# A change to a kernel

A Trainium2 kernel in raw Bass. Each change is traced through the code before it is run; then its result is given, and at the end why.

## The inputs

From the reference program:

~~~python
kernel_name = 'mk_decoder_postln_d2_seqx_r8_d598a5'
~~~

The reference program's inputs, by name, type and shape:

~~~text
x: float32 [32, 128, 128]
ctx_1024: float32 [32, 128, 128]
L0_attn_Wq: float32 [128, 128]
L0_attn_bq: float32 [128]
L0_attn_Wk: float32 [128, 128]
L0_attn_bk: float32 [128]
L0_attn_Wv: float32 [128, 128]
L0_attn_bv: float32 [128]
L0_attn_Wo: float32 [128, 128]
L0_attn_bo: float32 [128]
L0_attn_dist_scale: float32 []
L0_attn_W1: float32 [128, 512]
L0_attn_b1: float32 [512]
L0_attn_W2: float32 [512, 128]
L0_attn_b2: float32 [128]
L0_attn_ln1_g: float32 [128]
L0_attn_ln1_b: float32 [128]
L0_attn_ln2_g: float32 [128]
L0_attn_ln2_b: float32 [128]
L0_xattn_Wq: float32 [128, 128]
L0_xattn_bq: float32 [128]
L0_xattn_Wk: float32 [128, 128]
L0_xattn_bk: float32 [128]
L0_xattn_Wv: float32 [128, 128]
L0_xattn_bv: float32 [128]
L0_xattn_Wo: float32 [128, 128]
L0_xattn_bo: float32 [128]
L0_ffn_Wg: float32 [8, 128]
L0_ffn_W1: float32 [8, 256, 128]
L0_ffn_b1: float32 [8, 256]
L0_ffn_W2: float32 [8, 256, 128]
L0_ffn_b2: float32 [8, 256]
L0_ffn_W3: float32 [8, 128, 256]
L0_ffn_b3: float32 [8, 128]
L1_attn_w_qkv: float32 [128, 384]
L1_attn_w_proj: float32 [128, 128]
L1_attn_b_proj: float32 [128]
L1_xattn_Wi: float32 [128, 128]
L1_xattn_bi: float32 [128]
L1_xattn_Wg: float32 [128, 128]
L1_xattn_bg: float32 [128]
L1_xattn_A: float32 [128, 128]
L1_xattn_Bm: float32 [128, 128]
L1_xattn_Wo: float32 [128, 128]
L1_xattn_bo: float32 [128]
L1_xattn_decay: float32 [1, 16, 1]
L1_ffn_switch_w: float32 [128, 8]
L1_ffn_switch_b: float32 [8]
L1_ffn_w1: float32 [8, 128, 512]
L1_ffn_b1: float32 [8, 512]
L1_ffn_w2: float32 [8, 512, 128]
L1_ffn_b2: float32 [8, 128]
~~~

## The kernel

This version passes the check below. Parts that the changes do not touch are left out, as marked.

~~~python
from contextlib import ExitStack
import numpy as np
import concourse.bass as bass
from concourse import mybir
F32 = mybir.dt.float32
BF16 = mybir.dt.bfloat16
I32 = mybir.dt.int32
U32 = mybir.dt.uint32
ACT = mybir.ActivationFunctionType
ALU = mybir.AluOpType
AX = mybir.AxisListType
P = 128
BATCH = 32
SLOTS = 4
TURNS = BATCH // SLOTS
HEADS = 16
DH = P // HEADS
G = 4
VC = 32
SCALE = float(np.float32(1.0) / np.sqrt(np.float32(DH)))
EPS = 1e-5
MASKED = -1e30
WINDOW = 64
# ... lines 24 to 30 left out
class Chain:
    def __init__(self, eng, sem, turn, per_turn):
        self.eng, self.sem, self.turn, self.per_turn, self.count = eng, sem, turn, per_turn, 0
    def mark(self, ins):
        ins.then_inc(self.sem, 1)
        self.count += 1
        return self.sem, self.turn * self.per_turn + self.count
    def wait(self, step):
        self.eng.wait_ge(*step)
    def close(self):
        assert self.count == self.per_turn, f"per_turn should be {self.count}"
LEAD = 8
def give_leads(eng, ctx):
    for sem in ctx.led:
# ... lines 45 to 50 left out
    def sem(self, name, lead=0):
        self.sems.append(self.nc.alloc_semaphore(name))
        if lead:
            self.led.append(self.sems[-1])
        return self.sems[-1]
# ... lines 56 to 60 left out
def bcast(ap, n):
    return ap.unsqueeze(2).to_broadcast([ap.shape[0], ap.shape[1], n])
# ... lines 63 to 76 left out
def load_constants(nc, ctx, d):
    c = dict()
    loads = []
    def sb(name, shape, dt=F32):
        return ctx.enter_context(nc.sbuf_tensor("c_" + name, shape, dt))
    def packed(name, members):
        tile, at = sb(name, [P, sum(n for _, n in members)]), 0
# ... lines 84 to 94 left out
    c["bias0"] = sb("bias0", [P, HEADS, P])
# ... lines 96 to 135 left out
            nc.vector.scalar_tensor_tensor(out=c["bias0"][:], in0=repeat(c["dist"][:], HEADS), scalar=c["nds"][:],
                                           in1=c["bias0"][:], op0=ALU.mult, op1=ALU.add).then_inc(made, 1)
            dve.wait_ge(made, 1)
    return c
def norm_buffers(nc, ctx, tag, c):
    def sb(name, shape):
        return ctx.enter_context(nc.sbuf_tensor(f"{tag}_{name}", shape, F32))
# ... lines 143 to 145 left out
def dve_norm_begin(nc, dve, n, chain, src, src_step, gain=None):
# ... lines 147 to 161 left out
def dve_norm_end(nc, dve, n, chain, index, src, steps, dst, offset=None, free=None, done=None):
    steps = list(steps)
    dve.wait_ge(n["rstd_ready"], index + 1)
    for s in range(SLOTS):
        if free:
            free(s)
        if offset:
            chain.wait(steps[s])
            ins = nc.vector.scalar_tensor_tensor(out=dst[s], in0=src[s], scalar=n["rstd"][:, s:s + 1], in1=offset[s],
                                                 op0=ALU.mult, op1=ALU.add)
        else:
            ins = nc.vector.tensor_scalar(dst[s], src[s], n["mv"][:, s, 0:1], n["rstd"][:, s:s + 1],
                                          ALU.subtract, ALU.mult)
# ... lines 175 to 180 left out
def dve_norm(nc, dve, n, chain, index, src, src_step, dst, affine=None, free=None, done=None):
# ... lines 182 to 186 left out
    nc.gpsimd.tensor_tensor(n["rstd"][:], n["ve"][:], c["minus_half"][:], ALU.pow).then_inc(n["rstd_ready"], 1)
def banks(nc, ctx, tag):
    def by_slot(name):
        return [ctx.enter_context(nc.psum_tensor(f"{tag}_bank_{name}{s}", [P, 512], F32)) for s in range(SLOTS)]
    return dict(x=by_slot("x"), y=by_slot("y"))
LOGITS, COUNTS = 2, 3
def route_buffers(nc, ctx, tag, picks):
    def sb(name, shape, dt=F32):
        return ctx.enter_context(nc.sbuf_tensor(f"{tag}_{name}", shape, dt))
    def sem(name, lead=0):
        return ctx.sem(f"{tag}_{name}", lead)
    return dict(picks=picks, logits=sb("logits", [P, SLOTS, EXPERTS]), top=sb("top", [P, SLOTS, 8]),
                at=sb("at", [P, SLOTS, 8], U32), at_f=sb("at_f", [P, SLOTS, 8]),
# ... lines 200 to 216 left out
        for before in range(s):
# ... lines 218 to 222 left out
def dve_route(nc, dve, r, c, chain, turn, bank, gate_bias, kept):
# ... lines 224 to 231 left out
    else:
        step = chain.mark(nc.vector.tensor_tensor(r["logits"][:], logits, repeat(gate_bias[:], SLOTS), ALU.add))
# ... lines 234 to 244 left out
    for q in range(picks):
        step = chain.mark(nc.vector.tensor_tensor(r["hot"][q][:], repeat(c["iota8"][:], SLOTS),
# ... lines 247 to 265 left out
    step = chain.mark(nc.vector.tensor_tensor(r["place"][:], counts[:, 0:SLOTS, :], repeat(taken[:], SLOTS), ALU.add))
    chain.wait(step)
    after = chain.mark(nc.vector.tensor_tensor(taken[:], counts[:, SLOTS, :], taken[:], ALU.add))
# ... lines 269 to 281 left out
def pool_scatter(nc, pool, r, c, turn, src, dst):
    pool.wait_ge(r["rows_ready"], LEAD + turn + 1)
    stand_alone(pool, c)
    for s in range(SLOTS):
        for q in range(r["picks"]):
            nc.gpsimd.indirect_dma_start(out=dst, out_offset=bass.IndirectOffsetOnAxis(ap=r["row_u"][:, s, q:q + 1], axis=0),
                                         in_=src[s][:], in_offset=None).then_inc(r["scattered"][s], 16)
# ... lines 289 to 292 left out
def ring(nc, ctx, name, shape, n, dt=F32):
    return [ctx.enter_context(nc.sbuf_tensor(f"{name}_{k}", shape, dt)) for k in range(n)]
SHIFT = 4
FRAME = 2 * G
def at(tick, offset, count=BATCH):
    n, rest = divmod(tick - offset, FRAME)
    return n if rest == 0 and 0 <= n < count else None
# ... lines 300 to 302 left out
def unit_at(tick):
    frame, place = divmod(tick, FRAME)
    n = frame - SHIFT * (place // G)
    return (place // G, n, place % G) if 0 <= n < BATCH else None
ENCODE_TICKS = range(-10, FRAME * (BATCH + SHIFT) + 48)
UNIT_NUMBER = {tick: k for k, tick in enumerate(t for t in ENCODE_TICKS if unit_at(t))}
def turns(uses):
    return {use: k for k, use in enumerate(uses)}
VEC_TURNS = turns([("bias", 0)] + [use for tick in ENCODE_TICKS for use in (
# ... lines 312 to 318 stand in the diff
        def sem(name, lead=0):
            return ctx.sem("e_" + name, lead)
        def tiles(name, shape, n=2):
            return ring(nc, ctx, "e_" + name, shape, n)
        def bank(name):
            return ctx.enter_context(nc.psum_tensor(f"e_bank_{name}", [P, 512], F32))
        quad = ctx.enter_context(nc.psum_tensor("e_bank_scores", [P, G, 512], F32))
        turned_bank, mix_bank, vec_bank, act_bank = bank("turned"), bank("mix"), bank("vec"), bank("act")
        r = route_buffers(nc, ctx, "e", 2)
        kept = keep["route0"]
        xin, cin, xc = tiles("x_in", [P, P], 4), tiles("ctx_in", [P, P], 4), tiles("xT_ctxT", [P, 2 * P], 6)
        x_bo, x_ln2b, x1_b2, x2_bo = (tiles("x_bo", [P, P], 4), tiles("x_ln2b", [P, P], 5), tiles("x1_b2", [P, P], 3),
                                      tiles("x2_bo", [P, P], 4))
        qkk, q1 = tiles("q_k_k", [P, 3, P], 6), tiles("q1", [P, P])
        k_place = [tiles("k0_by_place", [P, G, P]), tiles("k1_by_place", [P, G, P])]
        va = [tiles("values0", [P, HEADS, VC], 3), tiles("values1", [P, HEADS, VC], 3)]
        nmax, sc, pr, pt = (tiles("neg_max", [P, G], 4), tiles("scores", [P, G, P], 4), tiles("probs", [P, G, P], 3),
                            tiles("probs_t", [P, G * P]))
        ot, rs, mix, mixT = tiles("mix_t", [P, G * P]), tiles("rsum", [P, HEADS]), tiles("mix", [P, P]), tiles("mixT", [P, P])
        sub1, sub2, sub3, sub4 = tiles("sub1", [P, P]), tiles("sub2", [P, P]), tiles("sub3", [P, P]), tiles("sub4", [P, P])
        x1, x1T, hid = tiles("x1", [P, P]), tiles("x1T", [P, P]), tiles("hidden", [P, FF1])
        x2, x3, xT23 = tiles("x2", [P, P]), tiles("x3", [P, P], 10), tiles("x2T_x3T", [P, 2, P], 7)
        stats, mv = tiles("stats", [P, 6], 8), tiles("mean_var", [P, 2], 8)
        ve, rstd = tiles("var_eps", [P, 1], 8), tiles("rstd", [P, 1], 8)
        bvT, bo = ctx.enter_context(nc.sbuf_tensor("e_bvT", [P, 2, P], F32)), ctx.enter_context(nc.sbuf_tensor("e_bo", [P, 2, P], F32))
        bias3 = ctx.enter_context(nc.sbuf_tensor("e_bias3", [P, 3], F32))
        x_loaded = [sem(f"x_loaded{k}") for k in range(4)]
        ctx_saved, x3_saved = [sem(f"ctx_saved{k}") for k in range(6)], [sem(f"x3_saved{k}") for k in range(10)]
        vec_written, vec_read, act_written, act_read = sem("vec_written"), sem("vec_read"), sem("act_written"), sem("act_read")
        x_summed, x1_b2_ready, x2_bo_ready, k0_ready, k1_ready = (
            sem("x_summed"), sem("x1_b2_ready"), sem("x2_bo_ready"), sem("k0_ready"), sem("k1_ready"))
# ... lines 350 to 356 stand in the diff
        @block.sync
        def _(sp):
            give_leads(sp, ctx)
            def load(n):
                if n >= 4:
                    sp.wait_ge(act_written, ACT_TURNS["x", n - 4] + 1)
                    sp.wait_ge(x_summed, n - 3)
                sp.dma_start(xin[n % 4][:], dram_tile(d["x"], n)).then_inc(x_loaded[n % 4], 16)
                sp.dma_start(cin[n % 4][:], dram_tile(d["ctx"], n)).then_inc(x_loaded[n % 4], 16)
            for n in range(4):
                load(n)
            sp.wait_ge(act_written, ACT_TURNS["x", 0] + 1)
            load_experts(sp, keep, experts0, d, ("m_wgv", "m_wd", "m_bgv", "m_bd"))
            for tick in ENCODE_TICKS:
                if (n := at(tick, -8)) is not None:
                    sp.wait_ge(act_read, ACT_TURNS["x", n] + 1)
                    sp.dma_start(dram_tile(scr["ctxT"], n), xc[n % 6][:, P:2 * P]).then_inc(ctx_saved[n % 6], 16)
                    if n + 4 < BATCH:
                        load(n + 4)
                if (n := at(tick, 51)) is not None:
                    sp.wait_ge(x3_ready, n + 1)
# ... lines 378 to 383 left out
        def _(pool):
            def power(kind, n):
                slot = 2 * kind + n % 2
                pool.wait_ge(var_ready[kind], n + 1)
                nc.gpsimd.tensor_tensor(rstd[slot][:], ve[slot][:], c["minus_half"][:, 0:1], ALU.pow).then_inc(rstd_ready[kind], 1)
            def by_place(att, n):
                nc.gpsimd.tensor_tensor(k_place[att][n % 2][:], repeat(qkk[n % 6][:, 1 + att, :], G), bcast(c["mask_q"][:], P), ALU.mult)\
                    .then_inc((k0_ready, k1_ready)[att], 1)
            for tick in ENCODE_TICKS:
                if (n := at(tick, -8)) is not None:
                    pool.wait_ge(x_loaded[n % 4], (n // 4) * 32 + 32)
                    if n == 0:
                        pool.wait_ge(vec_read, 1)
                    if n >= 4:
                        pool.wait_ge(vec_read, VEC_TURNS["wo0", n - 4] + 1)
                    nc.gpsimd.tensor_tensor(x_bo[n % 4][:], xin[n % 4][:], bo[:, 0, :], ALU.add)
                    if n >= 5:
                        pool.wait_ge(var_ready[2], n - 4)
                    nc.gpsimd.tensor_tensor(x_ln2b[n % 5][:], xin[n % 4][:], c["ln2_b"][:], ALU.add).then_inc(x_summed, 1)
                if (n := at(tick, -6)) is not None:
                    pool.wait_ge(vec_read, VEC_TURNS["qk", n] + 1)
                    if n >= 2:
                        pool.wait_ge(scores_done, UNIT_NUMBER[8 * n - 16] // G + 1)
                    by_place(0, n)
                if (n := at(tick, 26)) is not None:
                    pool.wait_ge(x2_ready, n + 1)
# ... lines 410 to 418 stand in the diff
                    nc.gpsimd.tensor_tensor(x1_b2[n % 3][:], x1[n % 2][:], c["a_b2"][:], ALU.add).then_inc(x1_b2_ready, 1)
                if (n := at(tick, 28)) is not None:
# ... lines 421 to 431 stand in the diff
                if (n := group_at(tick, 80)) is not None:
                    pool_scattered(pool, r, n // SLOTS)
        @block.tensor
        def _(pe):
            def turn(k):
                pe.wait_ge(probs_ready, k + 1)
                if k:
                    pe.wait_ge(probs_t_ready, k)
# ... lines 440 to 442 left out
            def weigh(att, n, g, k):
                pe.wait_ge(probs_t_ready, k + 1)
                if g == 0:
                    pe.wait_ge(act_read, ACT_TURNS["q1v1" if att else "v0", n] + 1)
                    if k:
                        pe.wait_ge(mix_copied, k // G)
                for j in range(G):
                    last = nc.tensor.matmul(mix_bank[32 * j:32 * j + VC, g * P:(g + 1) * P], lhsT=va[att][n % 3][:, G * g + j, :],
                                            rhs=pt[k % 2][:, j * P:(j + 1) * P], start=True, stop=True)
                last.then_inc(mixed, 1)
            def window(k, g):
                if k >= G:
                    pe.wait_ge(bank_read, k - G + g + 1)
                nc.tensor.matmul(quad[:, g, :], lhsT=c["ident_bf"][:], rhs=repeat(c["window_bf"][:], G), start=True, stop=False)
            def scores(att, n, k):
                if att:
                    pe.wait_ge(k1_ready, n + 1)
                    pe.wait_ge(act_read, ACT_TURNS["q1v1", n] + 1)
                else:
                    pe.wait_ge(k0_ready, n + 1)
                    if k:
                        pe.wait_ge(bank_read, k)
                for g in range(G):
                    rows = slice(32 * g, 32 * g + 32)
                    q = q1[n % 2][rows, :] if att else qkk[n % 6][rows, 0, :]
                    last = nc.tensor.matmul(quad[:, g, :], lhsT=q, rhs=k_place[att][n % 2][rows, :, :].rearrange("p j u -> p (j u)"),
                                            start=not att, stop=True)
                last.then_inc(scores_done, 1)
            def vec_free(name, n):
                pe.wait_ge(vec_read, VEC_TURNS[name, n])
            def act_free(name, n):
                pe.wait_ge(act_read, ACT_TURNS[name, n])
            nc.tensor.transpose(act_bank[:, 0:P], c["a_bv"][:], c["ident"][:])
            nc.tensor.transpose(act_bank[:, P:2 * P], c["x_bv"][:], c["ident"][:]).then_inc(act_written, 1)
            pe.wait_ge(act_read, 1)
            nc.tensor.matmul(vec_bank[:, 0:P], lhsT=bvT[:, 0, :], rhs=c["a_wo"][:], start=True, stop=True)
            nc.tensor.matmul(vec_bank[:, P:2 * P], lhsT=bvT[:, 1, :], rhs=c["x_wo"][:], start=True, stop=True).then_inc(vec_written, 1)
            pe.wait_ge(buffers_set, 2)
            for tick in ENCODE_TICKS:
                place = tick % FRAME
                if place % G == 1 and unit_at(tick - 2):
                    weigh(*unit_at(tick - 2), UNIT_NUMBER[tick - 2])
                if unit_at(tick - 1):
# ... lines 486 to 496 stand in the diff
                    pe.wait_ge(act_read, ACT_TURNS["x", n] + 1)
                    vec_free("qk", n)
                    nc.tensor.matmul(vec_bank[:, 0:P], lhsT=c["a_wq"][:], rhs=xc[n % 6][:, 0:P], start=True, stop=True)
# ... lines 500 to 527 stand in the diff
                        pe.wait_ge(x2_ready, n + 1)
                        last = nc.tensor.transpose(act_bank[:, 0:P], x2[n % 2][:], c["ident"][:])
                    if n >= 3:
                        pe.wait_ge(x3_ready, n - 2)
                        last = nc.tensor.transpose(act_bank[:, P:2 * P], x3[(n - 3) % 10][:], c["ident"][:])
                    last.then_inc(act_written, 1)
                if (n := at(tick, 43)) is not None:
                    pe.wait_ge(mix_copied, UNIT_NUMBER[8 * n + 36] // G + 1)
                    vec_free("back1", n)
                    for k in range(G):
                        last = nc.tensor.transpose(vec_bank[:, k * P:(k + 1) * P], ot[1][:, k * P:(k + 1) * P], c["ident"][:])
                    last.then_inc(vec_written, 1)
                if (n := at(tick, 20)) is not None:
                    pe.wait_ge(act_read, ACT_TURNS["hidden", n] + 1)
                    vec_free("w2", n)
                    for k in range(FF1 // P):
                        last = nc.tensor.matmul(vec_bank[:, 0:P], lhsT=hid[n % 2][:, k * P:(k + 1) * P], rhs=c["a_w2"][:, k, :],
                                                start=k == 0, stop=k == FF1 // P - 1)
                    last.then_inc(vec_written, 1)
                if (n := at(tick, 28)) is not None:
                    pe.wait_ge(act_read, ACT_TURNS["x2x3", n] + 1)
                    nc.tensor.matmul(act_bank[:, 0:P], lhsT=c["x_wq"][:], rhs=xT23[n % 7][:, 0, :], start=True, stop=True)
                    nc.tensor.matmul(act_bank[:, P:2 * P], lhsT=xc[n % 6][:, P:2 * P], rhs=c["x_wv"][:], start=True, stop=True)\
                        .then_inc(act_written, 1)
                if (n := group_at(tick, 61)) is not None:
                    pe.wait_ge(act_read, ACT_TURNS["x2x3", n + 3] + 1)
# ... lines 554 to 557 left out
                    last.then_inc(vec_written, 1)
# ... lines 559 to 578 left out
                if (n := at(tick, 46)) is not None:
                    pe.wait_ge(act_read, ACT_TURNS["mix1", n] + 1)
                    vec_free("wo1", n)
                    nc.tensor.matmul(vec_bank[:, 0:P], lhsT=mixT[1][:], rhs=c["x_wo"][:], start=True, stop=True)\
                        .then_inc(vec_written, 1)
                if (n := at(tick, 15)) is not None:
                    pe.wait_ge(x1_ready, n + 1)
                    act_free("x1", n)
                    nc.tensor.transpose(act_bank[:, 0:P], x1[n % 2][:], c["ident"][:]).then_inc(act_written, 1)
                if (n := at(tick, 7)) is not None:
                    pe.wait_ge(mix_copied, UNIT_NUMBER[8 * n] // G + 1)
# ... lines 590 to 592 left out
                    last.then_inc(vec_written, 1)
        @block.scalar
        def _(act):
            def read(name, n):
                act.wait_ge(act_written, ACT_TURNS[name, n] + 1)
            read("bias", 0)
            nc.scalar.activation(bvT[:].rearrange("p a t -> p (a t)"), act_bank[:, 0:2 * P], ACT.Copy).then_inc(act_read, 1)
            act.wait_ge(buffers_set, 2)
            for tick in ENCODE_TICKS:
                for att, offset in ((0, 6), (1, 42)):
                    if (n := at(tick, offset)) is not None:
                        act.wait_ge(mixed, UNIT_NUMBER[tick - 6] + G)
                        nc.scalar.activation(ot[att][:], mix_bank[:], ACT.Copy).then_inc(mix_copied, 1)
                if unit_at(tick):
                    k = UNIT_NUMBER[tick]
                    if unit_at(tick)[0]:
                        act.wait_ge(bank_read, k + 1)
                        nc.scalar.activation(pr[k % 3][:], sc[k % 4][:], ACT.Exp).then_inc(probs_ready, 1)
                    else:
                        act.wait_ge(max_ready, k + 1)
                        for j in range(G):
# ... lines 614 to 627 stand in the diff
                                                    bias=c["a_b1"][:, k:k + 1])
                    last.then_inc(act_read, 1)
                if (n := at(tick, 28, BATCH + 3)) is not None:
                    read("x2x3", n)
                    both = slice(0 if n < BATCH else 1, 2 if n >= 3 else 1)
                    nc.scalar.activation(xT23[n % 7][:, both, :], act_bank[:, 0:2 * P].rearrange("p (a t) -> p a t", t=P)[:, both, :],
                                         ACT.Copy).then_inc(act_read, 1)
                if (n := at(tick, 29)) is not None:
                    read("q1v1", n)
                    nc.scalar.activation(q1[n % 2][:], act_bank[:, 0:P], ACT.Identity, bias=c["x_bq"][:])
                    nc.scalar.activation(va[1][n % 3][:, :, 0:DH], act_bank[:, P:2 * P].rearrange("p (h d) -> p h d", d=DH), ACT.Copy)\
                        .then_inc(act_read, 1)
                if (n := at(tick, 46)) is not None:
                    read("mix1", n)
                    nc.scalar.activation(mixT[1][:], act_bank[:, 0:P], ACT.Copy).then_inc(act_read, 1)
                if (n := at(tick, -9)) is not None:
                    read("x", n)
                    if n >= 6:
                        act.wait_ge(ctx_saved[n % 6], n // 6 * 16)
                    nc.scalar.activation(xc[n % 6][:], act_bank[:, 0:2 * P], ACT.Copy).then_inc(act_read, 1)
                if (n := at(tick, 16)) is not None:
                    read("x1", n)
                    nc.scalar.activation(x1T[n % 2][:], act_bank[:, 0:P], ACT.Copy).then_inc(act_read, 1)
                if unit_at(tick - 1):
                    k = UNIT_NUMBER[tick - 1]
# ... lines 653 to 657 left out
        def _(dve):
# ... lines 659 to 662 left out
            nc.vector.tensor_copy(kept["taken"][:], c["row_base"][:])
            for k, name in enumerate(("a_bq", "a_bk", "x_bk")):
                nc.vector.tensor_copy(bias3[:, k:k + 1], c[name][:])
            dve.wait_ge(buffers_set, 1)
            for k in range(3):
                nc.vector.memset(va[0][k][:, :, DH:DH + 1], 1.0)
                last = nc.vector.memset(va[1][k][:, :, DH:DH + 1], 1.0)
            last.then_inc(buffers_set, 1)
            dve.wait_ge(buffers_set, 2)
# ... lines 672 to 695 stand in the diff
            def of_turn(big, i, q):
                return big[:, i * SLOTS:(i + 1) * SLOTS, q:q + 1].rearrange("p n o -> p (n o)")
            def picked(n):
                i, wide = n // SLOTS, [P, SLOTS, EXPERTS]
                read("logits", n)
                if i:
                    dve.wait_ge(r["ex_ready"], i)
                nc.vector.tensor_copy(r["logits"][:], vec_bank[:, 0:SLOTS * EXPERTS].rearrange("p (s e) -> p s e", e=EXPERTS))\
                    .then_inc(vec_read, 1)
                dve.wait_ge(vec_read, VEC_TURNS["logits", n] + 1)
                stand_alone(dve, c)
                steps = [chain.mark(nc.vector.max(r["top"][:, s, :], r["logits"][:, s, :])) for s in range(SLOTS)]
                for s in range(SLOTS):
                    chain.wait(steps[s])
                    stand_alone(dve, c)
                    step = chain.mark(nc.vector.max_index(r["at"][:, s, :], r["top"][:, s, :], r["logits"][:, s, :]))
                nc.vector.tensor_tensor(r["gap"][:], r["top"][:], r["top"][:, :, 0:1].to_broadcast(wide), ALU.subtract)\
                    .then_inc(r["gap_ready"], 1)
                chain.wait(step)
                chain.wait(chain.mark(nc.vector.tensor_copy(r["at_f"][:], r["at"][:])))
                for q in range(2):
                    step = chain.mark(nc.vector.tensor_tensor(r["hot"][q][:], repeat(c["iota8"][:], SLOTS),
                                                              r["at_f"][:, :, q:q + 1].to_broadcast(wide), ALU.is_equal))
                chain.wait(step)
                nc.vector.tensor_tensor(r["any"][:], r["hot"][0][:], r["hot"][1][:], ALU.add).then_inc(r["hot_ready"], 1)
            def placed(n):
                i, taken = n // SLOTS, kept["taken"]
                dve.wait_ge(r["ex_ready"], i + 1)
                den = chain.mark(nc.vector.tensor_scalar_add(r["den"][:], r["ex"][:, :, 1], 1.0))
                read("counts", n)
                counts = vec_bank[:, 0:(SLOTS + 1) * EXPERTS].rearrange("p (s e) -> p s e", e=EXPERTS)
                place = chain.mark(nc.vector.tensor_tensor(r["place"][:], counts[:, 0:SLOTS, :], repeat(taken[:], SLOTS), ALU.add))
                chain.wait(den)
                den = chain.mark(nc.vector.reciprocal(r["den"][:], r["den"][:]))
                chain.wait(place)
                nc.vector.tensor_tensor(taken[:], counts[:, SLOTS, :], taken[:], ALU.add).then_inc(vec_read, 1)
                steps = [chain.mark(nc.vector.tensor_tensor(r["put"][q][:], r["hot"][q][:], r["place"][:], ALU.mult)) for q in range(2)]
                chain.wait(den)
                stand_alone(dve, c)
                nc.vector.tensor_copy(of_turn(kept["weights"], i, 0), r["den"][:])
                nc.vector.tensor_tensor(of_turn(kept["weights"], i, 1), r["den"][:], r["ex"][:, :, 1], ALU.mult)
                for q in range(2):
                    chain.wait(steps[q])
                    step = chain.mark(nc.vector.reduce_sum(of_turn(kept["rows"], i, q), r["put"][q][:], AX.X))
                chain.wait(step)
# ... lines 741 to 747 stand in the diff
            for tick in ENCODE_TICKS:
                if unit_at(tick):
                    (att, n, g), k = unit_at(tick), UNIT_NUMBER[tick]
                    bank = quad[:, g, :].rearrange("p (j u) -> p j u", j=G)
                    dve.wait_ge(scores_done, k // G + 1)
                    if k >= 4:
# ... lines 754 to 800 stand in the diff
                if (n := group_at(tick, 62)) is not None:
# ... lines 802 to 817 stand in the diff
            return ctx.enter_context(nc.sbuf_tensor(f"{tag}_{name}", shape, dt))
        def sem(name, lead=0):
            return ctx.sem(f"{tag}_{name}", lead)
        tiles, picks = kept["tiles"], kept["picks"]
        need_f, need_i, need = sb("need_f", [P, EXPERTS]), sb("need_i", [P, EXPERTS], I32), sb("need", [P, EXPERTS])
        pad_f, pad = sb("pad_f", [P, EXPERTS]), sb("pad", [P, EXPERTS], U32)
        end, last = sb("end", [P, EXPERTS]), sb("last", [P, 1])
        tile, past = sb("tile", [P, tiles]), sb("past", [P, tiles, EXPERTS])
        weighed, expert, first = sb("weighed", [P, tiles, EXPERTS]), sb("expert", [P, tiles]), sb("first", [P, tiles])
# ... lines 827 to 880 left out
def expert_buffers(nc, ctx, tag, down):
    def sb(name, shape):
        return ctx.enter_context(nc.sbuf_tensor(name + tag, shape, F32))
# ... lines 884 to 891 left out
def phase_experts(nc, c, keep, kept, e, tag, gated, sorted_rows, out_rows, loaded):
    with Phase(nc) as ctx:
        def sb(name, shape, dt=F32):
            return [ctx.enter_context(nc.sbuf_tensor(f"{tag}_{name}{s}", shape, dt)) for s in range(SLOTS)]
        def sem(name, lead=0):
            return ctx.sem(f"{tag}_{name}", lead)
        wide = [ctx.enter_context(nc.psum_tensor(f"{tag}_wide{s}", [P, FF1], F32)) for s in range(SLOTS)]
        turned_rows, sums = ([ctx.enter_context(nc.psum_tensor(f"{tag}_{name}{s}", [P, 512], F32)) for s in range(2)]
                             for name in ("turned_rows", "sums"))
        hidden = FF0 if gated else FF1
# ... lines 902 to 1057 left out
def gather_buffers(nc, ctx, tag, picks, sets=1):
    def sb(name, shape, dt=F32):
        return [ctx.enter_context(nc.sbuf_tensor(f"{tag}_{name}{h}", shape, dt)) for h in range(sets)]
# ... lines 1061 to 1065 left out
def pool_gather(nc, pool, g, c, kept, turn, src, h=0):
# ... lines 1067 to 1079 left out
def phase_decode(nc, c, d, keep, scr, xT_all, experts1):
    with Phase(nc) as ctx:
        def sem(name):
            return ctx.sem("d_" + name)
        def tiles(name, shape, n=2):
            return ring(nc, ctx, "d_" + name, shape, n)
        def bank(name):
            return ctx.enter_context(nc.psum_tensor(f"d_bank_{name}", [P, 512], F32))
        route = keep["route0"]
        quad = ctx.enter_context(nc.psum_tensor("d_bank_scores", [P, G, 512], F32))
        turned_bank, mix_bank, vec_bank, act_bank = bank("turned"), bank("mix"), bank("vec"), bank("act")
        y = [tiles("first", [P, P], 4), tiles("second", [P, P], 4)]
        x3, sub4, x4, x4T, x4_bo = (tiles("x3", [P, P], 4), tiles("sub4", [P, P]), tiles("x4", [P, P]), tiles("x4T", [P, P]),
                                    tiles("x4_bo", [P, P], 7))
        halves, qk, k_place, va = (tiles("halves", [P, G, P]), tiles("q_k_rotated", [P, 2, P]), tiles("k_by_place", [P, G, P]),
                                   tiles("values", [P, HEADS, VC], 4))
        nmax, sc, pr, pt = (tiles("neg_max", [P, G], 4), tiles("scores", [P, G, P], 4), tiles("probs", [P, G, P], 3),
                            tiles("probs_t", [P, G * P]))
        ot, rs, mix, mixT = tiles("mix_t", [P, G * P]), tiles("rsum", [P, HEADS]), tiles("mix", [P, P]), tiles("mixT", [P, P])
        sub5, x5 = tiles("sub5", [P, P]), tiles("x5", [P, P])
        stats, mv = tiles("stats", [P, 6], 4), tiles("mean_var", [P, 2], 8)
        ve, rstd = tiles("var_eps", [P, 1], 8), tiles("rstd", [P, 1], 8)
# ... lines 1102 to 1109 left out
        mix_copied, mix_back, rsum_ready, mix_scaled, mix_turned, mixT_ready, attn_done = (
# ... lines 1111 to 1166 left out
        def _(pe):
            def mask(b, g):
                nc.tensor.matmul(quad[:, g, :], lhsT=c["ident_bf"][:], rhs=repeat(c["causal_bf"][:], G), start=True, stop=False)
            def scores(b):
                pe.wait_ge(k_ready, b + 1)
                for g in range(G):
                    rows = slice(32 * g, 32 * g + 32)
                    last = nc.tensor.matmul(quad[:, g, :], lhsT=qk[b % 2][rows, 0, :],
                                            rhs=k_place[b % 2][rows, :, :].rearrange("p j u -> p (j u)"), start=False, stop=True)
                last.then_inc(scores_done, 1)
# ... lines 1177 to 1295 left out
        def _(dve):
# ... lines 1297 to 1304 left out
            for tick in TICKS:
                if 0 <= tick < UNITS_ALL:
                    b, g = divmod(tick, G)
                    dve.wait_ge(scores_done, b + 1)
                    bank = quad[:, g, :].rearrange("p (j u) -> p j u", j=G)
# ... lines 1310 to 1390 left out
def phase_recurrent(nc, c, d, scr, xT_all, states):
    with Phase(nc) as ctx:
        def sb(name, shape, dt=F32):
            return ctx.enter_context(nc.sbuf_tensor("n_" + name, shape, dt))
        def sem(name, lead=0):
            return ctx.sem("n_" + name, lead)
# ... lines 1397 to 1559 left out
def phase_project(nc, c, d, scr, keep, xT_all, states):
    with Phase(nc) as ctx:
        def sb(name, shape, dt=F32):
            return ctx.enter_context(nc.sbuf_tensor(f"p_{name}", shape, dt))
        def sem(name, lead=0):
            return ctx.sem("p_" + name, lead)
        out_bank, sub_bank, x6_bank, logits_bank, counts_bank = (
            ctx.enter_context(nc.psum_tensor(f"p_bank_{name}", [P, 512], F32)) for name in ("out", "sub", "x6", "logits", "counts"))
# ... lines 1568 to 1579 left out
        def slot(bank, s):
# ... lines 1581 to 1656 left out
        def _(dve):
            sub_all = [slot(sub_bank, s) for s in range(SLOTS)]
            def sums(i, chain):
                dve.wait_ge(out_done, i + 1)
                nc.vector.scalar_tensor_tensor(out=subT[:], in0=out_bank[:].rearrange("p (s t) -> p s t", t=P), scalar=bo[:],
                                               in1=xT_all[:, bass.ds(i * SLOTS, SLOTS), :], op0=ALU.add, op1=ALU.add)\
                    .then_inc(subT_ready, 1)
                return dve_norm_begin(nc, dve, nrm, chain, sub_all, [(sub_done, i + 1)] * SLOTS)
# ... lines 1665 to 1687 left out
def phase_finish(nc, c, keep, scr, out):
    with Phase(nc) as ctx:
        def sb(name, shape, dt=F32):
            return [ctx.enter_context(nc.sbuf_tensor(f"f_{name}{s}", shape, dt)) for s in range(SLOTS)]
        def sem(name, lead=0):
            return ctx.sem("f_" + name, lead)
# ... lines 1694 to 1698 left out
        joined, x7_ready, dve_step = sem("joined"), sem("x7_ready", LEAD), sem("dve_step")
# ... lines 1700 to 1755 left out
def lay_out(inputs):
# ... lines 1757 to 1765 left out
    out = dict(
# ... lines 1767 to 1770 left out
        window=np.where(np.abs(t[:, None] - t[None, :]) <= WINDOW, 0.0, MASKED).astype(np.float32),
# ... lines 1772 to 1783 left out
        ln1_g=f["L0_attn_ln1_g"], ln1_b=f["L0_attn_ln1_b"], ln2_g=f["L0_attn_ln2_g"], ln2_b=f["L0_attn_ln2_b"],
        x_wq=con(f["L0_xattn_Wq"].T), x_wk=con(f["L0_xattn_Wk"].T), x_wv=con(f["L0_xattn_Wv"].T),
        x_wo=con(f["L0_xattn_Wo"].T), x_bq=f["L0_xattn_bq"], x_bk=f["L0_xattn_bk"], x_bv=f["L0_xattn_bv"],
        x_bo=f["L0_xattn_bo"], gate0=con(f["L0_ffn_Wg"].T),
# ... lines 1788 to 1808 left out
    out.update(matrices=matrices, rows=rows)
    return {k: con(v) for k, v in out.items()}
def keep_buffers(nc, ctx):
    def sb(name, shape, dt=F32):
        return ctx.enter_context(nc.sbuf_tensor("keep_" + name, shape, dt))
# ... lines 1814 to 1858 left out
~~~

## The check

Each version is built for the chip and then run in the instruction-level simulator with its race detector on. The run must end, and the outputs must be finite and agree with the reference within bounds. A version can fail by a data race, a semaphore race, a deadlock, NaN or inf, wrong values, a read of memory that it has not written, or a refusal by the build. The simulator fills memory that was never written with NaN and refuses most reads of bytes that still belong to an earlier tile. The race detector takes semaphore waits and drains, with what follows from them, as order. Queue order serves between TensorE's matmuls and transposes, except in the row-tile case below; on another engine it does not order a compute instruction's write after an earlier compute instruction's read, whatever the distance. It also counts as data races, when nothing orders them, two engines on one PSUM bank and 32-partition quadrant, reads included; two matmuls from different row tiles of one tiling mode into one bank and quadrant; and two Pool instructions in which different Q7 cores both read or both write the same 16 partitions, the cores being counted from each operand's start partition. A wait on an engine's compute instruction covers its earlier compute instructions. Most reads of SBUF or PSUM bytes last written under another tensor's name are refused, padding included.

## Change 1, to the kernel above

~~~diff
--- before.py
+++ after.py
@@ -312,7 +312,7 @@
     ("qk", at(tick, -8)), ("wo0", at(tick, 10)), ("back1", at(tick, 43)), ("w2", at(tick, 20)), ("logits", group_at(tick, 61)),
     ("counts", group_at(tick, 69)), ("wo1", at(tick, 46)), ("back0", at(tick, 7))) if use[1] is not None])
 ACT_TURNS = turns([("bias", 0)] + [use for tick in ENCODE_TICKS for use in (
-    ("v0", at(tick, -8)), ("mix0", at(tick, 9)), ("hidden", at(tick, 18)), ("x2x3", at(tick, 27, BATCH + 3)), ("q1v1", at(tick, 28)),
+    ("mix0", at(tick, 8)), ("hidden", at(tick, 17)), ("v0", at(tick, -6)), ("x2x3", at(tick, 27, BATCH + 3)), ("q1v1", at(tick, 28)),
     ("mix1", at(tick, 45)), ("x", at(tick, -10)), ("x1", at(tick, 15))) if use[1] is not None])
 def phase_encode(nc, c, d, scr, keep, experts0):
     with Phase(nc) as ctx:
@@ -350,7 +350,8 @@
         scores_done, max_ready, bank_read, probs_ready, probs_turned, probs_t_ready, mixed, mix_copied = (
             sem("scores_done"), sem("max_ready"), sem("bank_read"), sem("probs_ready"), sem("probs_turned"),
             sem("probs_t_ready"), sem("mixed"), sem("mix_copied"))
-        rsum_ready, x1_ready, x2_ready, x3_ready = sem("rsum_ready"), sem("x1_ready"), sem("x2_ready"), sem("x3_ready")
+        rsum_ready, x1_ready, x2_ready, x3_ready = ([sem("rsum0_ready"), sem("rsum1_ready")], sem("x1_ready"), sem("x2_ready"),
+                                                    sem("x3_ready"))
         var_ready, rstd_ready = [sem(f"var{k}_ready") for k in range(4)], [sem(f"rstd{k}_ready") for k in range(4)]
         links, buffers_set = sem("links"), sem("buffers_set")
         block = ctx.enter_context(nc.Block())
@@ -410,9 +411,9 @@
                     if n >= 4:
                         pool.wait_ge(vec_read, VEC_TURNS["wo1", n - 4] + 1)
                     nc.gpsimd.tensor_tensor(x2_bo[n % 4][:], x2[n % 2][:], bo[:, 1, :], ALU.add).then_inc(x2_bo_ready, 1)
-                if (n := at(tick, 11)) is not None:
+                if (n := at(tick, 12)) is not None:
                     power(0, n)
-                if (n := at(tick, 13)) is not None:
+                if (n := at(tick, 14)) is not None:
                     pool.wait_ge(x1_ready, n + 1)
                     if n >= 3:
                         pool.wait_ge(vec_read, VEC_TURNS["w2", n - 3] + 1)
@@ -421,11 +422,11 @@
                     if n >= 2:
                         pool.wait_ge(scores_done, UNIT_NUMBER[8 * n + 20] // G + 1)
                     by_place(1, n)
-                if (n := at(tick, 21)) is not None:
+                if (n := at(tick, 23)) is not None:
                     power(1, n)
-                if (n := at(tick, 47)) is not None:
+                if (n := at(tick, 48)) is not None:
                     power(3, n)
-                if (n := at(tick, 23)) is not None:
+                if (n := at(tick, 25)) is not None:
                     power(2, n)
                 if (n := group_at(tick, 71)) is not None:
                     pool_scatter(nc, pool, r, c, n // SLOTS, [x3[(n - 3 + s) % 10] for s in range(SLOTS)], scr["sorted0"])
@@ -486,11 +487,6 @@
                     turn(UNIT_NUMBER[tick - 1])
                 if place % G != 1 and unit_at(tick - 2):
                     weigh(*unit_at(tick - 2), UNIT_NUMBER[tick - 2])
-                if place == 3 and unit_at(tick + 1):
-                    k = UNIT_NUMBER[tick + 1]
-                    window(k, 2)
-                    window(k, 3)
-                    scores(1, unit_at(tick + 1)[1], k)
                 if place == 7 and unit_at(tick + 1):
                     scores(0, unit_at(tick + 1)[1], UNIT_NUMBER[tick + 1])
                 if (n := at(tick, -8)) is not None:
@@ -500,28 +496,31 @@
                     nc.tensor.matmul(vec_bank[:, P:2 * P], lhsT=c["a_wk"][:], rhs=xc[n % 6][:, 0:P], start=True, stop=True)
                     nc.tensor.matmul(vec_bank[:, 2 * P:3 * P], lhsT=c["x_wk"][:], rhs=xc[n % 6][:, P:2 * P], start=True, stop=True)\
                         .then_inc(vec_written, 1)
-                    act_free("v0", n)
-                    nc.tensor.matmul(act_bank[:, 0:P], lhsT=xc[n % 6][:, 0:P], rhs=c["a_wv"][:], start=True, stop=True)\
-                        .then_inc(act_written, 1)
-                if (n := at(tick, 9)) is not None:
+                if (n := at(tick, 8)) is not None:
                     pe.wait_ge(vec_read, VEC_TURNS["back0", n] + 1)
                     act_free("mix0", n)
                     nc.tensor.transpose(act_bank[:, 0:P], mix[0][:], c["ident"][:]).then_inc(act_written, 1)
-                if (n := at(tick, 10)) is not None:
-                    pe.wait_ge(act_read, ACT_TURNS["mix0", n] + 1)
-                    vec_free("wo0", n)
-                    nc.tensor.matmul(vec_bank[:, 0:P], lhsT=mixT[0][:], rhs=c["a_wo"][:], start=True, stop=True)\
-                        .then_inc(vec_written, 1)
-                if (n := at(tick, 18)) is not None:
+                if (n := at(tick, 17)) is not None:
                     pe.wait_ge(act_read, ACT_TURNS["x1", n] + 1)
                     act_free("hidden", n)
                     for k in range(FF1 // P):
                         last = nc.tensor.matmul(act_bank[:, k * P:(k + 1) * P], lhsT=c["a_w1"][:, k * P:(k + 1) * P],
                                                 rhs=x1T[n % 2][:], start=True, stop=True)
                     last.then_inc(act_written, 1)
+                if (n := at(tick, 10)) is not None:
+                    pe.wait_ge(act_read, ACT_TURNS["mix0", n] + 1)
+                    vec_free("wo0", n)
+                    nc.tensor.matmul(vec_bank[:, 0:P], lhsT=mixT[0][:], rhs=c["a_wo"][:], start=True, stop=True)\
+                        .then_inc(vec_written, 1)
                 if place == 2 and unit_at(tick + 2):
-                    window(UNIT_NUMBER[tick + 2], 0)
-                    window(UNIT_NUMBER[tick + 2], 1)
+                    k = UNIT_NUMBER[tick + 2]
+                    for g in range(G):
+                        window(k, g)
+                    scores(1, unit_at(tick + 2)[1], k)
+                if (n := at(tick, -6)) is not None:
+                    act_free("v0", n)
+                    nc.tensor.matmul(act_bank[:, 0:P], lhsT=xc[n % 6][:, 0:P], rhs=c["a_wv"][:], start=True, stop=True)\
+                        .then_inc(act_written, 1)
                 if (n := at(tick, 27, BATCH + 3)) is not None:
                     act_free("x2x3", n)
                     if n < BATCH:
@@ -614,14 +613,14 @@
                             last = nc.scalar.activation(pr[k % 3][:, j, :], sc[k % 4][:, j, :], ACT.Exp, bias=nmax[k % 4][:, j:j + 1],
                                                         scale=1.0)
                         last.then_inc(probs_ready, 1)
-                if (n := at(tick, -7)) is not None:
+                if (n := at(tick, -5)) is not None:
                     read("v0", n)
                     nc.scalar.activation(va[0][n % 3][:, :, 0:DH], act_bank[:, 0:P].rearrange("p (h d) -> p h d", d=DH), ACT.Copy)\
                         .then_inc(act_read, 1)
-                if (n := at(tick, 10)) is not None:
+                if (n := at(tick, 9)) is not None:
                     read("mix0", n)
                     nc.scalar.activation(mixT[0][:], act_bank[:, 0:P], ACT.Copy).then_inc(act_read, 1)
-                if (n := at(tick, 19)) is not None:
+                if (n := at(tick, 18)) is not None:
                     read("hidden", n)
                     for k in range(FF1 // P):
                         last = nc.scalar.activation(hid[n % 2][:, k * P:(k + 1) * P], act_bank[:, k * P:(k + 1) * P], ACT.Relu,
@@ -672,24 +671,27 @@
             chain = Chain(dve, links, 0, 0)
             def read(name, n):
                 dve.wait_ge(vec_written, VEC_TURNS[name, n] + 1)
-            def statistics(kind, n, src):
+            def spread(kind, n, src):
                 slot = 2 * kind + n % 2
-                chain.wait(chain.mark(nc.vector.bn_stats(stats[slot][:], src)))
-                mean = chain.mark(nc.vector.bn_aggr(mv[slot][:], stats[slot][:]))
-                chain.wait(mean)
+                return chain.mark(nc.vector.bn_stats(stats[slot][:], src))
+            def mean(kind, n, after):
+                slot = 2 * kind + n % 2
+                chain.wait(after)
+                return chain.mark(nc.vector.bn_aggr(mv[slot][:], stats[slot][:]))
+            def variance(kind, n, after):
+                slot = 2 * kind + n % 2
+                chain.wait(after)
                 nc.vector.tensor_scalar_add(ve[slot][:], mv[slot][:, 1:2], EPS).then_inc(var_ready[kind], 1)
             def joined(name, n, out, residual):
                 read(name, n)
                 nc.vector.tensor_tensor(out, vec_bank[:, 0:P], residual, ALU.add).then_inc(vec_read, 1)
-                dve.wait_ge(vec_read, VEC_TURNS[name, n] + 1)
+            def sums(att, n):
+                read(f"back{att}", n)
+                nc.vector.reciprocal(rs[att][:], vec_bank[:].rearrange("p (h c) -> p h c", c=VC)[:, :, DH]).then_inc(rsum_ready[att], 1)
             def scaled(att, n):
-                read(f"back{att}", n)
+                dve.wait_ge(rsum_ready[att], n + 1)
                 if n:
                     dve.wait_ge(act_read, ACT_TURNS[f"mix{att}", n - 1] + 1)
-                heads = vec_bank[:].rearrange("p (g j c) -> p g j c", c=VC, j=G)
-                nc.vector.reciprocal(rs[att][:], vec_bank[:].rearrange("p (h c) -> p h c", c=VC)[:, :, DH]).then_inc(rsum_ready, 1)
-                rsums[0] += 1
-                dve.wait_ge(rsum_ready, rsums[0])
                 nc.vector.tensor_tensor(mix[att][:].rearrange("p (h d) -> p h d", d=DH),
                                         vec_bank[:].rearrange("p (h c) -> p h c", c=VC)[:, :, 0:DH],
                                         bcast(rs[att][:], DH), ALU.mult).then_inc(vec_read, 1)
@@ -741,7 +743,6 @@
                 dve.wait_ge(r["rows_free"], LEAD + i * SLOTS)
                 stand_alone(dve, c)
                 nc.vector.tensor_copy(r["row_u"][:], kept["rows"][:, i * SLOTS:(i + 1) * SLOTS, :]).then_inc(r["rows_ready"], 1)
-            rsums = [0]
             read("bias", 0)
             nc.vector.tensor_tensor(bo[:, 0, :], vec_bank[:, 0:P], c["a_bo"][:], ALU.add)
             nc.vector.tensor_tensor(bo[:, 1, :], vec_bank[:, P:2 * P], c["x_bo"][:], ALU.add).then_inc(vec_read, 1)
@@ -754,47 +755,94 @@
                         dve.wait_ge(probs_ready, k - 3)
                     if att:
                         nc.vector.tensor_reduce(nmax[k % 4][:], bank, AX.X, ALU.max, negate=True).then_inc(max_ready, 1)
+                    else:
+                        nc.vector.tensor_tensor(sc[k % 4][:], bank, c["bias0"][:, G * g:G * g + G, :], ALU.add).then_inc(bank_read, 1)
+                if (n := at(tick, 8)) is not None:
+                    sums(0, n)
+                if (n := at(tick, 24)) is not None:
+                    dve.wait_ge(rstd_ready[1], n + 1)
+                    chain.wait(gained2)
+                    shaped = chain.mark(nc.vector.scalar_tensor_tensor(
+                        out=sub3[n % 2][:], in0=sub2[n % 2][:], scalar=rstd[2 + n % 2][:], in1=x_ln2b[n % 5][:],
+                        op0=ALU.mult, op1=ALU.add))
+                if (n := at(tick, 48)) is not None:
+                    mean3 = mean(3, n, spread3)
+                if (n := at(tick, 25)) is not None:
+                    mean2 = mean(2, n, spread2)
+                if (n := at(tick, -6)) is not None:
+                    read("qk", n)
+                    nc.vector.tensor_tensor(qkk[n % 6][:], vec_bank[:, 0:3 * P].rearrange("p (a t) -> p a t", t=P), bcast(bias3[:], P),
+                                            ALU.add).then_inc(vec_read, 1)
+                if (n := at(tick, 11)) is not None:
+                    joined("wo0", n, sub1[n % 2][:], x_bo[n % 4][:])
+                if (n := at(tick, 12)) is not None:
+                    mean0 = mean(0, n, spread0)
+                if (n := at(tick, 44)) is not None:
+                    sums(1, n)
+                if (n := at(tick, 13)) is not None:
+                    chain.wait(mean0)
+                    gained = chain.mark(nc.vector.scalar_tensor_tensor(
+                        out=sub1[n % 2][:], in0=sub1[n % 2][:], scalar=mv[n % 2][:, 0:1], in1=c["ln1_g"][:],
+                        op0=ALU.subtract, op1=ALU.mult))
+                if (n := at(tick, 22)) is not None:
+                    dve.wait_ge(vec_read, VEC_TURNS["w2", n] + 1)
+                    spread1 = spread(1, n, sub2[n % 2][:])
+                if (n := at(tick, 47)) is not None:
+                    joined("wo1", n, sub4[n % 2][:], x2_bo[n % 4][:])
+                if (n := at(tick, 23)) is not None:
+                    variance(1, n, mean1)
+                if unit_at(tick):
+                    (att, n, g), k = unit_at(tick), UNIT_NUMBER[tick]
+                    bank = quad[:, g, :].rearrange("p (j u) -> p j u", j=G)
+                    if att:
                         dve.wait_ge(max_ready, k + 1)
                         nc.vector.tensor_tensor(sc[k % 4][:], bank, bcast(nmax[k % 4][:], P), ALU.add).then_inc(bank_read, 1)
                     else:
-                        nc.vector.tensor_tensor(sc[k % 4][:], bank, c["bias0"][:, G * g:G * g + G, :], ALU.add).then_inc(bank_read, 1)
                         dve.wait_ge(bank_read, k + 1)
                         nc.vector.tensor_reduce(nmax[k % 4][:], sc[k % 4][:], AX.X, ALU.max, negate=True).then_inc(max_ready, 1)
                 if (n := at(tick, 8)) is not None:
                     scaled(0, n)
-                if (n := at(tick, 49)) is not None:
+                if (n := at(tick, 24)) is not None:
+                    chain.wait(shaped)
+                    spread2 = spread(2, n, sub3[n % 2][:])
+                if (n := at(tick, 48)) is not None:
+                    variance(3, n, mean3)
+                if (n := at(tick, 25)) is not None:
+                    variance(2, n, mean2)
+                if (n := at(tick, 50)) is not None:
                     dve.wait_ge(rstd_ready[3], n + 1)
                     if n >= 10:
                         dve.wait_ge(x3_saved[n % 10], n // 10 * 16)
                         dve.wait_ge(r["rows_free"], LEAD + n - 9)
                     nc.vector.tensor_scalar(x3[n % 10][:], sub4[n % 2][:], mv[6 + n % 2][:, 0:1], rstd[6 + n % 2][:],
                                             ALU.subtract, ALU.mult).then_inc(x3_ready, 1)
-                if (n := at(tick, -6)) is not None:
-                    read("qk", n)
-                    nc.vector.tensor_tensor(qkk[n % 6][:], vec_bank[:, 0:3 * P].rearrange("p (a t) -> p a t", t=P), bcast(bias3[:], P),
-                                            ALU.add).then_inc(vec_read, 1)
                 if (n := at(tick, 26)) is not None:
                     dve.wait_ge(rstd_ready[2], n + 1)
                     nc.vector.tensor_scalar(x2[n % 2][:], sub3[n % 2][:], mv[4 + n % 2][:, 0:1], rstd[4 + n % 2][:],
                                             ALU.subtract, ALU.mult).then_inc(x2_ready, 1)
                 if (n := at(tick, 11)) is not None:
-                    joined("wo0", n, sub1[n % 2][:], x_bo[n % 4][:])
-                    statistics(0, n, sub1[n % 2][:])
-                    gained = chain.mark(nc.vector.scalar_tensor_tensor(
-                        out=sub1[n % 2][:], in0=sub1[n % 2][:], scalar=mv[n % 2][:, 0:1], in1=c["ln1_g"][:],
-                        op0=ALU.subtract, op1=ALU.mult))
+                    dve.wait_ge(vec_read, VEC_TURNS["wo0", n] + 1)
+                    spread0 = spread(0, n, sub1[n % 2][:])
                 if (n := at(tick, 44)) is not None:
                     scaled(1, n)
-                if (n := at(tick, 13)) is not None:
+                if (n := at(tick, 12)) is not None:
+                    variance(0, n, mean0)
+                if (n := at(tick, 21)) is not None:
+                    joined("w2", n, sub2[n % 2][:], x1_b2[n % 3][:])
+                if (n := at(tick, 14)) is not None:
                     dve.wait_ge(rstd_ready[0], n + 1)
                     chain.wait(gained)
                     if n >= 2:
                         dve.wait_ge(x1_b2_ready, n - 1)
                     nc.vector.scalar_tensor_tensor(out=x1[n % 2][:], in0=sub1[n % 2][:], scalar=rstd[n % 2][:], in1=c["ln1_b"][:],
                                                    op0=ALU.mult, op1=ALU.add).then_inc(x1_ready, 1)
-                if (n := at(tick, 21)) is not None:
-                    joined("w2", n, sub2[n % 2][:], x1_b2[n % 3][:])
-                    statistics(1, n, sub2[n % 2][:])
+                if (n := at(tick, 22)) is not None:
+                    mean1 = mean(1, n, spread1)
+                if (n := at(tick, 47)) is not None:
+                    dve.wait_ge(vec_read, VEC_TURNS["wo1", n] + 1)
+                    spread3 = spread(3, n, sub4[n % 2][:])
+                if (n := at(tick, 23)) is not None:
+                    chain.wait(mean1)
                     gained2 = chain.mark(nc.vector.scalar_tensor_tensor(
                         out=sub2[n % 2][:], in0=sub2[n % 2][:], scalar=mv[2 + n % 2][:, 0:1], in1=c["ln2_g"][:],
                         op0=ALU.subtract, op1=ALU.mult))
@@ -802,16 +850,6 @@
                     picked(n)
                 if (n := group_at(tick, 70)) is not None:
                     placed(n)
-                if (n := at(tick, 47)) is not None:
-                    joined("wo1", n, sub4[n % 2][:], x2_bo[n % 4][:])
-                    statistics(3, n, sub4[n % 2][:])
-                if (n := at(tick, 23)) is not None:
-                    dve.wait_ge(rstd_ready[1], n + 1)
-                    chain.wait(gained2)
-                    chain.wait(chain.mark(nc.vector.scalar_tensor_tensor(
-                        out=sub3[n % 2][:], in0=sub2[n % 2][:], scalar=rstd[2 + n % 2][:], in1=x_ln2b[n % 5][:],
-                        op0=ALU.mult, op1=ALU.add)))
-                    statistics(2, n, sub3[n % 2][:])
 def phase_table(nc, c, kept, tag, sorted_rows):
     with Phase(nc) as ctx:
         def sb(name, shape, dt=F32):
~~~

### Trace

1. The hunks, in order.
 - `ACT_TURNS`: `mix0` from 9 to 8, `hidden` from 18 to 17, `v0` from -8 to -6, and the order within a tick becomes mix0, hidden, v0, x2x3, q1v1, mix1, x, x1.
 - `rsum_ready` becomes two semaphores.
 - Pool: power(0) 11→12, x1_b2 13→14, power(1) 21→23, power(3) 47→48, power(2) 23→25.
 - PE: the place-3 scores(1) block moves to place 2 with all four windows; v0 goes to -6, mix0 to 8, hidden to 17; wo0 stands after hidden.
 - ACT: v0 read at -5, mix0 at 9, hidden at 18.
 - DVE: `statistics` is split into `spread`, `mean`, `variance`; `scaled` into `sums` and `scaled`; each tick has two halves around the second `unit_at` block.

2. Do the `ACT_TURNS` ticks mod 8 match PE program order? Residues: mix0 0, hidden 1, v0 2, x2x3 3, q1v1 4, mix1 5, x 6, x1 7. All eight differ, so order inside a tick never matters. PE issues mix0 at 8, hidden at 17, v0 at -6, x2x3 at 27, q1v1 at 28 and x1 at 15, as listed. ACT reads come one tick later: 9, 18, -5, 28, 29, 46, -9, 16. That is the same cyclic order, and each residue is alone there too.

3. `VEC_TURNS` is unchanged: qk -8 and back0 at 7, w2 20, wo0 10, back1 43, wo1 46, logits 61, counts 69. Residues: qk 0, wo0 2, back1 3, w2 4, logits 5, counts 5, wo1 6, back0 7. `group_at` is not printed; these two entries are untouched. DVE reads: qk at -6 (residue 2), wo0 at 11 (3), back1 at 44 (4), w2 at 21 (5), logits 62 (6), wo1 47 (7), back0 at 8 (0). The cyclic order holds: back0 (7→0), qk (0→2), wo0 (2→3), back1 (3→4), w2 (4→5), logits, counts (5→6), wo1 (6→7). `placed` stands at `group_at(tick, 70)`, after `picked`, as before.

4. Does a vec bank reader release too early? `sums` reads column DH and increments only `rsum_ready`; `scaled` increments `vec_read`. `vec_free` therefore covers both. `rsum_ready[att]` reaches n+1 after the n-th reciprocal, and `scaled` waits n+1. Rewriting `rs[att]` at n+1 follows the multiply of n: PE needs `vec_read` past back{att} n before the next turn is written, and `read` in `sums` inherits it.

5. qk against `vec_free`: PE at tick 8n-8 waits `VEC_TURNS["qk", n]`, meaning back0 of the preceding tick is read. DVE reads back0 at a tick of residue 0, the same tick. PE mix0 at residue 0 also waits for back0 read, but stands after qk; both need DVE's `scaled` of that tick, in the second half. Can that deadlock? DVE's first half at residue 0 needs `scores_done` for that tick's unit (att 0, g=0): `scores(0)` is issued at place 7, earlier. `scaled` waits for mix{n-1} read by ACT, at tick 8n+1. Nothing circular.

6. PE now issues `scores(1, …)` at place 2, two ticks before place 4. With k = `UNIT_NUMBER[tick+2]`, a multiple of 4, `window(k, g)` waits `bank_read >= k-4+g+1`, up to k. Units k-4..k-1 lie at places 0..3, so window g=3 needs DVE's unit at place 3, processed at DVE tick 3, while PE is at tick 2. What does DVE need from PE before finishing place 3's unit? DVE tick 2: `scores_done` k//G already there; `read("qk")` from PE residue 0; `variance`, power waits, Pool work. DVE tick 3, first half: the att 0 unit is `tensor_tensor ... bank_read` right after `scores_done` and `probs_ready`. With index m=k-1, `probs_ready >= m-3` needs ACT's unit m-4, an earlier frame.

7. DVE tick 2 second half holds: x3 at 50 (`rstd_ready[3]`, from power(3) at Pool tick 48), x2 at 26, x1's residue 6 elsewhere. x3's `x3_saved` and `rows_free` belong to older turns. None needs PE beyond tick 2's window block: DVE 48 reads nothing of PE; wo1 at 46 is earlier. DVE tick 3 reads wo0 (PE tick 10, residue 2), which stands before the place-2 block in PE order, and in any case after the first-half `bank_read`.

8. Does Pool hold DVE in a loop? Pool at residue 2: by_place(0) at -6 waits `vec_read` qk (DVE tick 2, first half) and `scores_done` of UNIT_NUMBER[8n-16]//G+1; Pool 26 waits `x2_ready` from DVE tick 26, whose x2 needs power(2), Pool 25. Pool by_place(1) for `k1_ready` is at tick 28, residue 4. PE's `scores(1, n, k)` waits `k1_ready >= n+1`. Unit (1, n, 0) is at tick 8n+36 (frame n+4, place 4), so PE's block is at 8n+34, after Pool's 8n+28 and `q1v1` read at 8n+29. Its Pool wait, `scores_done >= UNIT_NUMBER[8n+20]//G + 1`, is the scores of att 1 for n-2, issued at PE 8n+18. Earlier. Fine.

9. After scores(1) at PE place 2 comes v0 at -6, and PE tick 3 does `turn(UNIT_NUMBER[tick-1])` and `weigh`; the place-2 block itself blocks until DVE tick 3's first half. ACT then needs: tick 3 unit k-1 max_ready from DVE, not PE. `turn` at PE tick 3 is for the unit of tick 2, which needs only ACT. Does DVE reach tick 3 without PE's v0? Yes; v0 feeds `va[0]` via ACT tick -5 (residue 3), whose `act` read blocks ACT at tick 3 after its unit. DVE tick 3 needs `probs_ready` of m-4 only. DVE's first-half `bank_read` follows, PE proceeds, v0 is written.

10. ACT's `act_free("v0")` needs hidden read at ACT residue 2 (18), behind ACT tick 2's unit, which waits `max_ready` from DVE tick 2. DVE tick 2 units need nothing later. Then `act_free("hidden")` at PE 17 needs mix0's read at ACT 9, residue 1; the unit there needs DVE tick 1. Fine.

11. Is v0 in time? Unit (0, n, 0) is at tick 8n; `weigh` at 8n+2 waits for ACT read at 8n-5. `va[0][n%3]` overwritten by v0 n at ACT 8n-5 against mixes of n-3 at ticks up to 8n-19, with `mixed` waited by ACT at 8n-18. Closed. `xc[n%6]` for v0 at PE 8n-6 against rewrite at ACT 8(n+6)-9: ACT reads of later `act_written` cover it.

12. scores(1) also starts four windows with `start=True` then `start=False`: the four quad banks are distinct, per `quad[:, g, :]`. The row tiles 32*g go to separate banks. The window is a full-row matmul into the same bank, then a row-group matmul: the earlier placing had windows 2,3 directly before scores likewise. The tiling modes differ, and the rule names different row tiles of one tiling mode. First trip, k=4·SHIFT-worth of units: k≥G, so the wait applies. In the tail, with att 0 units ended, k-4..k-1 are att 1 units of the previous frame at places 4..7, DVE long past.

13. In those att 1 units, `bank_read` now comes in the second half, after `max_ready`. PE place 7 `scores(0)` waits `bank_read >= k`, needing DVE's place-7 unit second half. Between the halves at residue 7: `mean`-none, joined wo1 at 47 (PE 46, residue 6, earlier, `x2_bo_ready` not waited in print here), shaped etc. elsewhere. Residue 7 first half is only wo1; PE 46 stands before PE 47. For residue 4 the first half has `mean0` and `sums(1)` (PE 43, residue 3). Residue 5: `gained`. Residue 6: `spread1` at 22 waits its own `vec_read`. No cycle.

14. How is the residual ready? `joined("wo0")` reads `x_bo` and `joined("w2")` reads `x1_b2`, and no wait stands in the old or new text of `joined`. Does order follow? `x1_b2` n: Pool at 14; by PE 20 nothing printed waits `x1_b2_ready`, but DVE x1 of n≥2 waits n-1 only. Pool's power(1, n) at 23 needs DVE. Pool by_place(0) of n+3 at 8n+18 follows x1_b2 n, and `k0_ready` is waited by PE scores(0, n+3) at tick 8n+23, later than DVE 21. By_place(0) n+2 at Pool 8n+10 precedes 14. Is there another link?

15. Before the change, Pool 13 precedes by_place 8n+18 equally, and `joined("w2")` at 21 likewise. Candidate: Pool power(2, n-1) at 8n+17 follows Pool 14; x2 of n-1 at DVE 8n+18 waits `rstd_ready[2] >= n`, and a wait on a compute instruction covers Pool's earlier compute instructions. DVE 18 precedes 21, so x1_b2 is ordered. For n=0, power(2,-1) does not exist, nor power(3,·) (48), nor power(1,-1) at 15. Pool power(0, 1) at 20 follows Pool 14, and DVE waits `rstd_ready[0] >= 2` at 22, after 21. Pool at tick 16 does x_bo of n=3 (-8), `x_summed` 4, waited by SP only for loading; `load(7)` waits `x_summed >= 4`, then x_loaded feeds PE's x transposes of n=7 at 46, late.

16. Other n=0 links: by_place(0, 3) at Pool 18 →`k0_ready` 4 → PE scores(0,3) at tick 23. PE `w2` 0 at tick 20 waits `act_read` hidden, and scores(0,2) at 15 waits `k0_ready >= 3`, Pool tick 10, before 14. So at n=0 the printed lines show no order from Pool's x1_b2 to DVE's `joined("w2", 0)`, if lines left out hold none. Under the old schedule, power(0,1) at Pool 19 and DVE x1 of n=1 at 21 stood before `joined("w2", 0)` at 21 in DVE order: `rstd_ready[0] >= 2` closed it. The new code puts x1 at 22, after 21. The closing line was lost for n=0.

17. `x1_b2` for n=1: power(2,0) at Pool 25 follows Pool 22; DVE x2 at 26 precedes 29. Closed. `x_bo` n: DVE wo0 at 8n+11; scores(0, n) need by_place(0, n) at Pool -6, after -8. Closed. `x2_bo` n: Pool 26, by_place(1, n) at 28 → PE scores(1). Closed. `x_ln2b`: Pool -8, the same as `x_bo`.

18. Buffer reuse elsewhere: `sub1` n+2 and `mv` follow DVE waits on `rstd_ready`/`chain`. `gained` 13 waits mean0, x1 at 14 waits `gained`. `shaped` at 24 waits `gained2` of 23. Carried names keep one n each: mean1 set at 22 and used at 23; spread1 at 22 both halves. Closed.

19. Forecast: the two engines touch `x1_b2[0]` with nothing in print ordering Pool's write before DVE's read at tick 21. The detector goes by waits, so timing does not excuse it. A wait in the lines left out is the remaining doubt; `joined` itself is printed whole. The deadlock checks closed. A data race is expected first.

Verdict before the run: it fails with a data race (chance of passing: 17 in 100).

### Result

The version failed with a data race.

~~~text
RaceCondition: Single-core race (core 0)
READ(e_x1_b2_0) without proper synchronization with prior op WRITE(e_x1_b2_0) which is Pool instruction #16, but this READ is only synchronized with Pool instructions through #15.
Prior Instruction I-400 :  PL TensorTensor wait:S[e_x1_ready]>=1 out=[dt.float32@e_x1_b2_0_set:[[128, 128], [1, 128]]] in=[dt.float32@e_x1_0_set:[[128, 128], [1, 128]], dt.float32@c_rows_set+256:[[1377, 128], [1, 128]]] op=AluOpType.add  update:S[e_x1_b2_ready]++1
Current Instruction I-9374 : DVE TensorTensor wait:S[e_vec_written]>=10 out=[dt.float32@e_sub2_0_set:[[128, 128], [1, 128]]] in=[dt.float32@e_bank_vec_set:[[512, 128], [1, 128]], dt.float32@e_x1_b2_0_set:[[128, 128], [1, 128]]] op=AluOpType.add  update:S[e_vec_read]++1
~~~

## Trying a fix

Steps 15 and 16 found this fault. `WRITE(e_x1_b2_0)`, Pool instruction #16 (I-400), is unordered before DVE I-9374, `joined("w2", 0)`, whose `vec_written>=10` reaches Pool only through #15. A repair must supply DVE's own wait for `x1_b2_ready` at `n + 1`.

~~~diff
--- before.py
+++ after.py
@@ -829,4 +829,5 @@
                     variance(0, n, mean0)
                 if (n := at(tick, 21)) is not None:
+                    dve.wait_ge(x1_b2_ready, n + 1)
                     joined("w2", n, sub2[n % 2][:], x1_b2[n % 3][:])
                 if (n := at(tick, 14)) is not None:
~~~

Pool increments `x1_b2_ready` once per n on the write itself, so the wait orders that write before the read for every n. Pool's write at tick 14 needs `x1_ready` from DVE tick 14 and `w2` of n - 3, both before DVE tick 21, so no cycle appears. `x_bo` and `x2_bo` are ordered through `k0_ready` and `k1_ready`. The remaining risk is a second race hidden elsewhere in the large reordering. Chance of passing: 87 in 100.

The patched version passed the check.

The pass confirms that one wait orders the pair, and that no second race or deadlock showed; the patched version was not run on a chip. The patch cures the fault and keeps the whole change; DVE tick 21 now waits on Pool's add directly for every n, though only n = 0 lacked the order. "A repair must supply DVE's own wait" is too strong: PE could wait before `w2`, which `vec_written` would carry to DVE. No other place needs mending.

## Why change 1 failed

The deciding rule is the check's: semaphore waits, with what follows from them, order engines. The Trainium skill's architecture page calls unsynchronised access by independent engines a real hazard, so a chip is exposed too; whether DVE ever overtakes Pool there is not run. Before the change, the first trip was protected by accident, by the wait that x1 for n = 1 made just ahead of the read.

The trace in hindsight. Step 16 decided it: it named n = 0, the lost `rstd_ready[0] >= 2` and the tick it moved to, and the message confirms the pair.

False: step 12, "k=4·SHIFT-worth of units": the first att 1 unit is at tick 36, after att 0 units of frames 0 to 4, so k = 20, not 16; `k >= G` still holds. Step 13, "Residue 7 first half is only wo1": `variance(1, n, mean1)` at 23 also stands there; it needs no PE turn. Step 10, "ACT's `act_free("v0")`": that is a PE wait. Step 6, "variance, power waits": DVE has no `variance` at residue 2, only the waits on `rstd_ready` for x3 and x2; the conclusion stands. Step 14, "no wait stands": `joined` does wait for `vec_written` through `read`; what it lacks is a wait on Pool.

The result settles the doubt about a wait in left-out lines for this pair. The patched version shows no deadlock in this schedule.

To carry over. When ticks of one engine are shifted or its blocks reordered, list for each access that must follow another engine's and has no wait of its own which other wait used to cover it, and test the first trips separately, since a covering wait from the previous n does not exist at n = 0.
